# A change to a kernel

A Trainium2 kernel in raw Bass. Each change is traced through the code before it is run; then its result is given, and at the end why.

## The kernel

This version passes the check below.

~~~python
from contextlib import ExitStack
import concourse.bass as bass
from concourse import mybir
F32 = mybir.dt.float32
F32R = mybir.dt.float32r
I32 = mybir.dt.int32
I16 = mybir.dt.int16
U32 = mybir.dt.uint32
ALU = mybir.AluOpType
ACT = mybir.ActivationFunctionType
def bass_dlrm_tower(nc, gather_ids, xT_in, gather_table, small_ids, small_tables, w1_pairs, w1_dense, w2, params, out,
                    chunks, late):
    P = 128
    D = gather_table.shape[1]
    B = xT_in.shape[1]
    NL = len(chunks)
    TILES = B // P
    NT = 26 - (NL - late)
    FIRST_LATE = TILES // 2 if late else TILES
    NP = [(NT if t < FIRST_LATE else NT - late) // 2 for t in range(TILES)]
    FIRST_GATHER = [2 * sum(NP[:t]) for t in range(TILES + 1)]
    G = FIRST_GATHER[TILES]
    F = 27
    FS = 28
    SLOT = 32
    NS = P // SLOT
    NQ = P // NS
    HALF = (F - 1) // 2
    KP = w1_pairs.shape[0]
    NKP = w1_pairs.shape[1]
    H1 = w1_pairs.shape[2]
    H2 = w2.shape[2]
    J1, J2 = H1 // P, H2 // P
    QC = 8
    NCH = NQ // QC
    SC = QC * NS
    NB = TILES * NCH
    GB = 4
    RING = 24
    KMAX = max(chunks)
    NPAIR = NL // 2
    CHUNKS = [max(chunks[2 * j:2 * j + 2]) for j in range(NPAIR)]
    FULL = NPAIR - late // 2
    COLS = [B if j < FULL else B // TILES * (TILES - FIRST_LATE) for j in range(NPAIR)]
    TAB, HB, RAW, OH = 4, 4, 3, 8
    HK = chunks[0] // 2
    WARM = 16
    LAG = 3
    EARLY = 2 * FULL - LAG
    LAST = TILES - 1
    assert chunks[0] == chunks[1] == OH and F <= FS <= SLOT
    def batch_gathers(n):
        t, c = n // NCH, n % NCH
        return list(range(FIRST_GATHER[t] + (c * NP[t] + 1) // 2, FIRST_GATHER[t] + ((c + 1) * NP[t] + 1) // 2))
    batch_of = {g: n for n in range(NB) for g in batch_gathers(n)}
    def batch_copies(n):
        t = n // NCH
        blocks = [2 * (g - FIRST_GATHER[t]) + h for g in batch_gathers(n) for h in range(2)]
        return [(c, at[0] % NP[t], len(at), at[0] - blocks[0])
                for c in range(NCH) for at in [[b for b in blocks if b // NP[t] == c]] if at]
    def onehots_before(j):
        return sum(CHUNKS[:j])
    def onehots_made(j, k):
        return onehots_before(j) + k + 1 + CHUNKS[0]
    with ExitStack() as ctx:
        def sb(name, shape, dt=F32):
            return ctx.enter_context(nc.sbuf_tensor(name, shape, dt))
        def psum(name, shape):
            return ctx.enter_context(nc.psum_tensor(name, shape, F32))
        def sem(name):
            return ctx.enter_context(nc.semaphore(name))
        ids_sb = sb("ids_sb", [P, 2, G], I32)
        row_ids = sb("row_ids", [P, G], I32)
        rows = sb("rows", [P, RING, D])
        small_ids_sb = sb("small_ids_sb", [P, RAW, 2 * B], I16)
        table_sb = sb("table_sb", [P, TAB, KMAX, D])
        table_hi = sb("table_hi", [P, HB, KMAX, D], F32R)
        table_lo = sb("table_lo", [P, HB, KMAX, D], F32R)
        onehot = sb("onehot", [P, OH, 2 * B], F32R)
        row_no_i = sb("row_no_i", [P, KMAX], I32)
        row_no = sb("row_no", [P, KMAX])
        ident = sb("ident", [P, P])
        featT = sb("featT", [P, TILES, NQ, NS, FS])
        xT = sb("xT", [P, TILES, P])
        gramT = sb("gramT", [P, 2, F + HALF, SLOT])
        pairs = sb("pairs", [P, 2, F, HALF])
        pairsT = sb("pairsT", [P, 2, NKP, P])
        w1p_sb = sb("w1p_sb", [P, NKP, H1])
        w1d_sb = sb("w1d_sb", [P, 2, H1])
        w2_sb = sb("w2_sb", [P, J1, H2])
        par_sb = sb("par_sb", [P, J1 + J2 + J2])
        h1T = sb("h1T", [P, 2, J1, P])
        h2T = sb("h2T", [P, 2, J2, P])
        y_sb = sb("y_sb", [1, P, TILES])
        w1x = w1d_sb[:, 0, :]
        tr_ps = psum("tr_ps", [P, 2, GB, P])
        gram_ps = psum("gram_ps", [P, 2, NQ, SLOT])
        mlp_ps = psum("mlp_ps", [P, 2, 512])
        ids_in, x_in, w1p_in, w1d_in, w2_in, par_in = map(sem, (
            "ids_in", "x_in", "w1p_in", "w1d_in", "w2_in", "par_in"))
        first_ids_in, first_half_in = sem("first_ids_in"), sem("first_half_in")
        row_ids_ready, x_stored = sem("row_ids_ready"), sem("x_stored")
        rows_in = [sem(f"rows_in_{n}") for n in range(NB)]
        ident_zero, ident_ready = sem("ident_zero"), sem("ident_ready")
        w1x_ready = sem("w1x_ready")
        table_in = [sem(f"table_in_{i}") for i in range(NL)]
        small_ids_in = [sem(f"small_ids_in_{j}") for j in range(NPAIR)]
        iota_done, row_no_ready = sem("iota_done"), sem("row_no_ready")
        hi_ready, lo_ready, onehot_made = sem("hi_ready"), sem("lo_ready"), sem("onehot_made")
        onehot_used, lookup_stored = sem("onehot_used"), sem("lookup_stored")
        tr_done, tr_stored = sem("tr_done"), sem("tr_stored")
        gram_done = sem("gram_done")
        gramT_ready, pairs_ready = sem("gramT_ready"), sem("pairs_ready")
        pairsT_done, pairsT_ready = sem("pairsT_done"), sem("pairsT_ready")
        h1_done, h1_ready = sem("h1_done"), sem("h1_ready")
        h2_done, h2_ready = sem("h2_done"), sem("h2_ready")
        y_done, y_ready, y_out = sem("y_done"), sem("y_ready"), sem("y_out")
        def bank(n):
            half = slice(n % 2 * (NQ // 2), (n % 2 + 1) * (NQ // 2))
            return gram_ps[:, n // 2, half, :].rearrange("p q f -> p (q f)")
        def h1_block(t, j):
            if t == LAST:
                return (tr_ps[:, 0, 0, :], tr_ps[:, 1, 0, :], bank(0)[:, 0:P], bank(1)[:, 0:P])[j]
            return mlp_ps[:, j % 2, (j // 2) * P:(j // 2 + 1) * P]
        def pairs_block(t, c):
            if t == LAST:
                return (mlp_ps[0:KP, 1, 0:P], bank(2)[0:KP, 0:P], bank(3)[0:KP, 0:P])[c]
            return mlp_ps[0:KP, 1, c * P:(c + 1) * P]
        def accumulator(j, of):
            if j >= FULL:
                return mlp_ps[:, of, 0:COLS[j]]
            return bank(2 * (j % 2) + of)
        def batch_in_lookup(j, k):
            half = 2 * j + (k + 1) // (CHUNKS[j] // 2) - 1
            if (k + 1) % (CHUNKS[j] // 2) == 0 and half >= LAG:
                return half - LAG
            return None
        block = ctx.enter_context(nc.Block())
        @block.sync
        def _(sp):
            def pair_ids(j, columns):
                if j >= RAW:
                    sp.wait_ge(onehot_made, onehots_made(j - RAW, CHUNKS[j - RAW] - 1))
                first, count = columns.start, columns.stop - columns.start
                every = bass.AP(small_ids.tensor, small_ids[j:j + 1, :].offset + first, [[0, P], [1, count]])
                sp.dma_start(small_ids_sb[:, j % RAW, columns], every).then_inc(
                    first_ids_in if columns.start == 0 and j == 0 else small_ids_in[j], 16)
            def small_table(i, ks):
                if i >= TAB:
                    sp.wait_ge(lo_ready, i - TAB + 1)
                first = sum(chunks[:i])
                sp.dma_start(table_sb[:, i % TAB, ks, :],
                             small_tables[:, first + ks.start:first + ks.stop, :]).then_inc(
                    first_half_in if ks.stop < chunks[i] else table_in[i], 16)
            sp.dma_start(ids_sb[:, :, :], gather_ids).then_inc(ids_in, 16)
            pair_ids(0, slice(0, B))
            small_table(0, slice(0, HK))
            small_table(0, slice(HK, chunks[0]))
            pair_ids(0, slice(B, 2 * B))
            small_table(1, slice(0, chunks[1]))
            pair_ids(1, slice(0, 2 * COLS[1]))
            small_table(2, slice(0, chunks[2]))
            sp.dma_start(xT[:, :, :], xT_in.rearrange("d (t p) -> d t p", t=TILES)).then_inc(x_in, 16)
            small_table(3, slice(0, chunks[3]))
            for j in range(2, NPAIR):
                pair_ids(j, slice(0, 2 * COLS[j]))
                small_table(2 * j, slice(0, chunks[2 * j]))
                small_table(2 * j + 1, slice(0, chunks[2 * j + 1]))
            sp.dma_start(par_sb[:, :], params).then_inc(par_in, 16)
            sp.dma_start(w1d_sb[:, :, :], w1_dense).then_inc(w1d_in, 16)
            sp.dma_start(w1p_sb[0:KP, :, :], w1_pairs).then_inc(w1p_in, 16)
            sp.dma_start(w2_sb[:, :, :], w2).then_inc(w2_in, 16)
            sp.wait_ge(y_ready, TILES)
            sp.dma_start(out.rearrange("(a p t) o -> a p (t o)", a=1, t=TILES), y_sb[:, :, :]).then_inc(y_out, 16)
            sp.wait_ge(y_out, 16)
        @block.gpsimd
        def _(pool):
            nc.gpsimd.memset(ident[:, :], 0.0).then_inc(ident_zero, 1)
            pool.wait_ge(ident_zero, 1)
            nc.gpsimd.affine_select(out=ident[:, :], in_=ident[:, :], compare_op=ALU.not_equal, fill=1.0,
                                    base=0, pattern=[[-1, P]], channel_multiplier=1).then_inc(ident_ready, 1)
            nc.gpsimd.iota(row_no_i[:, :], pattern=[[P, KMAX]], base=0, channel_multiplier=1).then_inc(iota_done, 1)
            pool.wait_ge(row_ids_ready, 1)
            for g in range(G):
                if g >= RING and (g == RING or batch_of[g - RING] != batch_of[g - RING - 1]):
                    pool.wait_ge(tr_done, batch_of[g - RING] + 1)
                pool.indirect_dma_start(
                    out=rows[:, g % RING, :], out_offset=None, in_=gather_table,
                    in_offset=bass.IndirectOffsetOnAxis(ap=row_ids[:, g:g + 1].bitcast(U32), axis=0),
                ).then_inc(rows_in[batch_of[g]], 16)
        @block.scalar
        def _(act):
            def features(n):
                act.wait_ge(tr_done, n + 1)
                t, bank_columns = n // NCH, tr_ps[:, n % 2, :, :].rearrange("d g p -> d (g p)")
                for c, pair, count, at in batch_copies(n):
                    src = bank_columns[:, at * 2 * SC:(at + count) * 2 * SC]
                    dst = featT[:, t, c * QC:(c + 1) * QC, :, 1 + 2 * pair:1 + 2 * (pair + count)]
                    last = nc.scalar.copy(dst.rearrange("d q s (j u) -> d (q s) j u", u=2),
                                          src.rearrange("d (j s u) -> d s j u", j=count, u=2))
                last.then_inc(tr_stored, 1)
            def hidden1(t):
                if t >= 2:
                    act.wait_ge(h2_done, J2 * (t - 1))
                for j in range(J1):
                    act.wait_ge(h1_done, t * J1 + j + 1)
                    nc.scalar.activation(h1T[:, t % 2, j, :], h1_block(t, j), ACT.Relu,
                                         bias=par_sb[:, j:j + 1]).then_inc(h1_ready, 1)
            def hidden2(t):
                if t >= 2:
                    act.wait_ge(y_done, t - 1)
                for j in range(J2):
                    act.wait_ge(h2_done, t * J2 + j + 1)
                    nc.scalar.activation(h2T[:, t % 2, j, :], mlp_ps[:, j, 0:P], ACT.Relu,
                                         bias=par_sb[:, J1 + j:J1 + j + 1]).then_inc(h2_ready, 1)
            def result(t):
                act.wait_ge(y_done, t + 1)
                nc.scalar.copy(y_sb[0:1, :, t], mlp_ps[0:1, 0, 0:P]).then_inc(y_ready, 1)
            def high_part(i, ks):
                act.wait_ge(first_half_in if ks.stop < chunks[i] else table_in[i], 16)
                if i >= HB:
                    act.wait_ge(onehot_used, onehots_before((i - HB) // 2 + 1))
                nc.scalar.copy(table_hi[:, i % HB, ks, :], table_sb[:, i % TAB, ks, :]).then_inc(hi_ready, 1)
            def store_lookups(j):
                act.wait_ge(onehot_used, onehots_before(j + 1))
                if j < FULL:
                    src = gram_ps[:, j % 2, :, :].rearrange("d (i q) f -> d (q f) i", i=2)
                    dst = featT[:, :, :, :, 1 + NT + 2 * j:3 + NT + 2 * j]
                else:
                    src = mlp_ps[:, 0:2, 0:COLS[j]].rearrange("d i b -> d b i")
                    dst = featT[:, FIRST_LATE:TILES, :, :, 1 + NT - late:1 + NT]
                nc.scalar.copy(dst.rearrange("d t q s i -> d (t q s) i"), src).then_inc(lookup_stored, 1)
            high_part(0, slice(0, HK))
            high_part(0, slice(HK, chunks[0]))
            for i in range(1, 4):
                high_part(i, slice(0, chunks[i]))
            act.wait_ge(x_in, 16)
            nc.scalar.copy(featT[:, :, :, :, 0].rearrange("d t q s -> d t s q"),
                           xT[:, :, :].rearrange("d t (s q) -> d t s q", s=NS)).then_inc(x_stored, 1)
            for j in range(1, FULL):
                if j + 1 < NPAIR:
                    for i in (2 * j + 2, 2 * j + 3):
                        high_part(i, slice(0, chunks[i]))
                store_lookups(j - 1)
                for k in range(CHUNKS[j]):
                    n = batch_in_lookup(j, k)
                    if n is not None:
                        features(n)
            store_lookups(FULL - 1)
            features(7)
            if late:
                store_lookups(NPAIR - 1)
            act.wait_ge(par_in, 16)
            features(8)
            hidden1(0)
            features(9)
            hidden2(0)
            result(0)
            features(10)
            hidden1(1)
            features(11)
            hidden2(1)
            features(12)
            result(1)
            features(13)
            hidden1(2)
            features(14)
            hidden2(2)
            result(2)
            features(15)
            for c in range(NKP):
                act.wait_ge(pairsT_done, NKP * LAST + c + 1)
                nc.scalar.copy(pairsT[0:KP, LAST % 2, c, :], pairs_block(LAST, c)).then_inc(pairsT_ready, 1)
            hidden1(LAST)
            hidden2(LAST)
            result(LAST)
        @block.vector
        def _(dve):
            def arrange_pairs(t):
                dve.wait_ge(gram_done, NCH * (t + 1))
                src = gram_ps[:, t % 2, :, :].rearrange("p q g -> p g q")
                nc.vector.transpose(gramT[:, t % 2, 0:F, :], src[:, 0:F, :]).then_inc(gramT_ready, 1)
                dve.wait_ge(gramT_ready, 2 * t + 1)
                if t >= 2:
                    dve.wait_ge(pairsT_done, NKP * (t - 1))
                flat = gramT[:, t % 2, :, :].rearrange("p g f -> p (g f)")
                FC = F // NKP
                for c in range(NKP):
                    if c > 0:
                        dve.wait_ge(gramT_ready, 2 * t + 2)
                    diag = bass.AP(flat.tensor, flat.offset + SLOT + c * FC * (SLOT + 1),
                                   [list(flat.ap[0]), [SLOT + 1, FC], [SLOT, HALF]])
                    nc.vector.tensor_copy(pairs[:, t % 2, c * FC:(c + 1) * FC, :], diag).then_inc(pairs_ready, 1)
                    if c == 0:
                        nc.vector.transpose(gramT[:, t % 2, F:F + HALF, :], src[:, 0:HALF, :]).then_inc(gramT_ready, 1)
            def pairs_turned(t):
                if t >= 2:
                    dve.wait_ge(h1_done, J1 * (t - 1))
                for c in range(NKP):
                    dve.wait_ge(pairsT_done, NKP * (t + 1))
                    nc.vector.tensor_copy(pairsT[0:KP, t % 2, c, :], pairs_block(t, c)).then_inc(pairsT_ready, 1)
            def low_part(i):
                dve.wait_ge(hi_ready, i + 2)
                if i >= HB:
                    dve.wait_ge(onehot_used, onehots_before((i - HB) // 2 + 1))
                nc.vector.tensor_tensor(table_lo[:, i % HB, 0:chunks[i], :], table_sb[:, i % TAB, 0:chunks[i], :],
                                        table_hi[:, i % HB, 0:chunks[i], :].bitcast(F32),
                                        ALU.subtract).then_inc(lo_ready, 1)
            def make_onehot(j, k, columns):
                n = onehots_before(j) + k
                if n >= OH:
                    dve.wait_ge(onehot_used, n - OH + 1)
                nc.vector.tensor_scalar(onehot[:, n % OH, columns], small_ids_sb[:, j % RAW, columns],
                                        row_no[:, k:k + 1], None, ALU.is_equal).then_inc(onehot_made, 1)
            def both_columns(j, k):
                return slice(0 if k < chunks[2 * j] else COLS[j], 2 * COLS[j] if k < chunks[2 * j + 1] else COLS[j])
            dve.wait_ge(ids_in, 16)
            nc.vector.tensor_tensor(row_ids[:, :], ids_sb[:, 0, :], ids_sb[:, 1, :],
                                    ALU.add).then_inc(row_ids_ready, 1)
            dve.wait_ge(iota_done, 1)
            nc.vector.tensor_copy(row_no[:, :], row_no_i[:, :]).then_inc(row_no_ready, 1)
            dve.wait_ge(row_no_ready, 1)
            dve.wait_ge(first_ids_in, 16)
            for k in range(OH):
                make_onehot(0, k, slice(0, B))
            low_part(0)
            dve.wait_ge(small_ids_in[0], 16)
            for k in range(OH):
                make_onehot(0, k, slice(B, 2 * B))
            low_part(1)
            low_part(2)
            low_part(3)
            for j in range(1, NPAIR):
                dve.wait_ge(small_ids_in[j], 16)
                for k in range(CHUNKS[j]):
                    make_onehot(j, k, both_columns(j, k))
                if j + 1 < NPAIR:
                    low_part(2 * j + 2)
                    low_part(2 * j + 3)
            dve.wait_ge(w1d_in, 16)
            nc.vector.tensor_tensor(w1x, w1d_sb[:, 0, :], w1d_sb[:, 1, :], ALU.add).then_inc(w1x_ready, 1)
            for t in range(TILES):
                arrange_pairs(t)
                if t < LAST:
                    pairs_turned(t)
        @block.tensor
        def _(pe):
            def turn_rows(n):
                gathers = batch_gathers(n)
                pe.wait_ge(rows_in[n], 16 * len(gathers))
                if n >= 2:
                    pe.wait_ge(tr_stored, n - 1)
                for i, g in enumerate(gathers):
                    last = nc.tensor.transpose(tr_ps[:, n % 2, i, :], rows[:, g % RING, :], ident[:, :])
                last.then_inc(tr_done, 1)
            def gram_chunk(t, c):
                pe.wait_ge(tr_stored, t * NCH + c + 1)
                if c == 0:
                    pe.wait_ge(lookup_stored, FULL if t < FIRST_LATE else NPAIR)
                if t >= 2 and c == 0:
                    pe.wait_ge(gramT_ready, 2 * (t - 1))
                for i in range(QC):
                    q = c * QC + i
                    for j in range(NS):
                        one_sample = featT[:, t, q, j, 0:F]
                        last = nc.tensor.matmul(gram_ps[SLOT * j:SLOT * j + F, t % 2, q, 0:F], one_sample, one_sample,
                                                start=True, stop=True)
                last.then_inc(gram_done, 1)
            def turn_pairs_chunk(t, c):
                if t == 0:
                    pe.wait_ge(lookup_stored, NPAIR)
                elif c == 0:
                    pe.wait_ge(h2_ready, J2 * t)
                flat = pairs[:, t % 2, :, :].rearrange("p f k -> p (f k)")
                pe.wait_ge(pairs_ready, NKP * t + c + 1)
                nc.tensor.transpose(pairs_block(t, c), flat[:, c * KP:(c + 1) * KP],
                                    ident[:, :]).then_inc(pairsT_done, 1)
            def turn_pairs(t):
                for c in range(NKP):
                    turn_pairs_chunk(t, c)
            def layer1_dense(t, j):
                nc.tensor.matmul(h1_block(t, j), w1x[:, j * P:(j + 1) * P], xT[:, t, :], start=True, stop=False)
            def layer1_pairs(t, j, c):
                last = nc.tensor.matmul(h1_block(t, j), w1p_sb[0:KP, c, j * P:(j + 1) * P],
                                        pairsT[0:KP, t % 2, c, :], start=False, stop=(c == NKP - 1))
                if c == NKP - 1:
                    last.then_inc(h1_done, 1)
            def layer1(t):
                pe.wait_ge(pairsT_ready, NKP * (t + 1))
                if t >= 1:
                    pe.wait_ge(y_ready, t)
                for j in range(J1):
                    if j >= 2:
                        pe.wait_ge(h1_ready, t * J1 + j - 1)
                    layer1_dense(t, j)
                    for c in range(NKP):
                        layer1_pairs(t, j, c)
            def layer1_last(t, c):
                pe.wait_ge(pairsT_ready, NKP * t + c + 1)
                for j in range(J1):
                    layer1_pairs(t, j, c)
            def layer2_product(t, j, c):
                last = nc.tensor.matmul(mlp_ps[:, j, 0:P], w2_sb[:, c, j * P:(j + 1) * P],
                                        h1T[:, t % 2, c, :], start=(c == 0), stop=(c == J1 - 1))
                if c == J1 - 1:
                    last.then_inc(h2_done, 1)
            def layer2(t):
                for j in range(J2):
                    pe.wait_ge(h1_ready, t * J1 + J1 - 1 + j)
                    for c in range(J1):
                        if j == 0 and c == J1 - 1:
                            pe.wait_ge(h1_ready, (t + 1) * J1)
                        layer2_product(t, j, c)
            def layer2_last(t):
                pe.wait_ge(y_ready, t)
                for c in range(J1):
                    pe.wait_ge(h1_ready, t * J1 + c + 1)
                    for j in range(J2):
                        layer2_product(t, j, c)
            def layer3(t):
                for c in range(J2):
                    pe.wait_ge(h2_ready, t * J2 + c + 1)
                    last = nc.tensor.matmul(mlp_ps[0:1, 0, 0:P], par_sb[:, J1 + J2 + c:J1 + J2 + c + 1],
                                            h2T[:, t % 2, c, :], start=(c == 0), stop=(c == J2 - 1))
                last.then_inc(y_done, 1)
            def keep_busy(count):
                for i in range(count):
                    nc.tensor.matmul(mlp_ps[:, 1, 0:P], ident[:, :], ident[:, :], start=True, stop=True)
            def lookup_product(j, k, part, of):
                i = 2 * j + of
                n = onehots_before(j) + k
                first = part is table_hi and k == 0
                final = part is table_lo and k == chunks[i] - 1
                return nc.tensor.matmul(accumulator(j, of), part[:, i % HB, k, :],
                                        onehot[:, n % OH, of * COLS[j]:(of + 1) * COLS[j]], start=first, stop=final)
            def rows_between(j, k):
                n = batch_in_lookup(j, k)
                if n is not None:
                    turn_rows(n)
            def first_lookups():
                for k in range(OH):
                    if k in (0, HK):
                        pe.wait_ge(hi_ready, 1 if k == 0 else 2)
                    pe.wait_ge(onehot_made, k + 1)
                    lookup_product(0, k, table_hi, 0)
                pe.wait_ge(lo_ready, 1)
                for k in range(OH):
                    lookup_product(0, k, table_lo, 0)
                pe.wait_ge(hi_ready, 3)
                for k in range(OH):
                    pe.wait_ge(onehot_made, OH + k + 1)
                    lookup_product(0, k, table_hi, 1)
                pe.wait_ge(lo_ready, 2)
                for k in range(OH):
                    lookup_product(0, k, table_lo, 1).then_inc(onehot_used, 1)
            def lookups(j, ks):
                if j >= 2 and ks.start == 0:
                    pe.wait_ge(lookup_stored, j - 1)
                for k in range(ks.start, ks.stop):
                    pe.wait_ge(lo_ready, 2 * j + 2)
                    pe.wait_ge(onehot_made, onehots_made(j, k))
                    for of in range(2):
                        if k < chunks[2 * j + of]:
                            lookup_product(j, k, table_hi, of)
                            last = lookup_product(j, k, table_lo, of)
                    last.then_inc(onehot_used, 1)
                    if j < FULL:
                        rows_between(j, k)
            def late_lookups(first, end):
                if late:
                    lookups(NPAIR - 1, slice(first, end))
            pe.wait_ge(ident_ready, 1)
            keep_busy(WARM)
            first_lookups()
            for j in range(1, FULL):
                lookups(j, slice(0, CHUNKS[j]))
            late_lookups(0, 3)
            turn_rows(7)
            pe.wait_ge(x_stored, 1)
            gram_chunk(0, 0)
            late_lookups(3, 4)
            gram_chunk(0, 1)
            late_lookups(4, 5)
            gram_chunk(0, 2)
            late_lookups(5, 6)
            gram_chunk(0, 3)
            late_lookups(6, 7)
            gram_chunk(1, 0)
            late_lookups(7, 8)
            gram_chunk(1, 1)
            late_lookups(8, CHUNKS[NPAIR - 1])
            turn_rows(8)
            turn_pairs(0)
            gram_chunk(1, 2)
            pe.wait_ge(w1x_ready, 1)
            pe.wait_ge(w1p_in, 16)
            layer1(0)
            turn_rows(9)
            gram_chunk(1, 3)
            pe.wait_ge(w2_in, 16)
            layer2(0)
            gram_chunk(2, 0)
            pe.wait_ge(par_in, 16)
            layer3(0)
            turn_pairs(1)
            turn_rows(10)
            gram_chunk(2, 1)
            layer1(1)
            turn_rows(11)
            gram_chunk(2, 2)
            layer2(1)
            gram_chunk(2, 3)
            turn_rows(12)
            layer3(1)
            gram_chunk(3, 0)
            turn_rows(13)
            turn_pairs(2)
            gram_chunk(3, 1)
            layer1(2)
            turn_rows(14)
            layer2(2)
            gram_chunk(3, 2)
            layer3(2)
            turn_rows(15)
            keep_busy(3)
            gram_chunk(3, 3)
            pe.wait_ge(gramT_ready, 2 * LAST)
            for j in range(J1):
                layer1_dense(LAST, j)
            turn_pairs_chunk(LAST, 0)
            turn_pairs_chunk(LAST, 1)
            layer1_last(LAST, 0)
            turn_pairs_chunk(LAST, 2)
            layer1_last(LAST, 1)
            layer1_last(LAST, 2)
            layer2_last(LAST)
            layer3(LAST)
def kernel(**inputs):
    import numpy as np
    import concourse.bacc as bacc
    from concourse.bass_utils import run_bass_kernel_spmd
    P = 128
    NT = 26
    SMALL, LATE = 10, 0
    LARGE = NT - SMALL + LATE
    F = NT + 1
    HALF = (F - 1) // 2
    dense = np.asarray(inputs["r_dense_features"])
    B, D = dense.shape
    TILES = B // P
    w1 = np.asarray(inputs["W_top1"])
    H1 = w1.shape[1]
    H2 = inputs["W_top2"].shape[1]
    by_size = sorted(range(NT), key=lambda f: inputs[f"tbl_{f}"].shape[0])
    small, large = by_size[:SMALL], sorted(by_size[SMALL:]) + by_size[SMALL - LATE:SMALL]
    slots = [0] + [1 + f for f in large + small[:SMALL - LATE]]
    place = np.zeros((F, F), np.int64)
    iu, ju = np.triu_indices(F, k=1)
    place[iu, ju] = place[ju, iu] = D + np.arange(len(iu))
    order = np.array([place[slots[f], slots[(f + k) % F]] for f in range(F) for k in range(1, HALF + 1)])
    KP = F * HALF // 3
    w1_pairs = w1[order].reshape(3, KP, H1).transpose(1, 0, 2)
    w1_dense = np.stack([w1[0:D], w1[D + len(iu):]], axis=1)
    w2 = np.asarray(inputs["W_top2"]).reshape(-1, P, H2).transpose(1, 0, 2)
    params = np.concatenate([np.asarray(inputs[k]).reshape(-1, P).T for k in ("b_top1", "b_top2", "W_top3")], axis=1)
    ids = np.asarray(inputs["ids"])
    xT = dense.reshape(P, TILES, D).transpose(2, 1, 0).reshape(D, B)
    by_table = ids[:, small].astype(np.int16).reshape(4, 32, TILES, SMALL).transpose(3, 2, 1, 0).reshape(SMALL, B)
    if LATE:
        by_table[SMALL - LATE] = np.concatenate([by_table[SMALL - LATE, B // 2:], by_table[SMALL - LATE + 1, B // 2:]])
    small_ids = by_table.reshape(SMALL // 2, 2 * B)
    sizes = [inputs[f"tbl_{f}"].shape[0] for f in large]
    first_row = np.concatenate([[0], np.cumsum(sizes)[:-1]]).astype(np.int32)
    columns = []
    for t in range(TILES):
        NP = (LARGE if t < TILES // 2 else LARGE - LATE) // 2
        p, i = np.meshgrid(np.arange(P), np.arange(2 * NP), indexing="ij")
        of_group, block = p % 64 // 2, 2 * i + p // 64
        group, feature = block // NP, 2 * (block % NP) + p % 2
        sample = ((of_group % 4) * 32 + group * 8 + of_group // 4) * TILES + t
        columns.append(np.stack([ids[:, large][sample, feature], first_row[feature]], axis=1))
    gather_ids = np.concatenate(columns, axis=2)
    gather_table = np.concatenate([np.asarray(inputs[f"tbl_{f}"]) for f in large], axis=0)
    chunks = [-(-inputs[f"tbl_{f}"].shape[0] // P) for f in small]
    padded = [np.pad(np.asarray(inputs[f"tbl_{f}"]), ((0, k * P - inputs[f"tbl_{f}"].shape[0]), (0, 0)))
              for f, k in zip(small, chunks)]
    small_tables = np.concatenate([a.reshape(k, P, D).transpose(1, 0, 2) for a, k in zip(padded, chunks)], axis=1)
    data = {"gather_ids": gather_ids, "small_ids": small_ids, "xT": xT, "gather_table": gather_table,
            "small_tables": small_tables, "w1_pairs": w1_pairs, "w1_dense": w1_dense, "w2": w2, "params": params}
    nc = bacc.Bacc("TRN2", target_bir_lowering=False, num_devices=1)
    arrays, aps = {}, {}
    for name, a in data.items():
        a = np.ascontiguousarray(a)
        arrays[f"in_{name}"] = a
        aps[name] = nc.dram_tensor(f"in_{name}", a.shape, mybir.dt.from_np(a.dtype), kind="ExternalInput").ap()
    out = nc.dram_tensor("out_y", (B, 1), F32, kind="ExternalOutput").ap()
    bass_dlrm_tower(nc, aps["gather_ids"], aps["xT"], aps["gather_table"], aps["small_ids"], aps["small_tables"],
                    aps["w1_pairs"], aps["w1_dense"], aps["w2"], aps["params"], out, chunks, LATE)
    r = run_bass_kernel_spmd(nc, [arrays], core_ids=[0])
    return r.results[0]["out_y"]
~~~

## The check

Each version is built for the chip and then run in the instruction-level simulator with its race detector on. The run must end, and the outputs must be finite and agree with the reference within bounds. A version can fail by a data race, a semaphore race, a deadlock, NaN or inf, wrong values, a read of memory that it has not written, or a refusal by the build. The simulator fills memory that was never written with NaN and refuses most reads of bytes that still belong to an earlier tile.

## Change 1, to the kernel above

~~~diff
--- before.py
+++ after.py
@@ -9,18 +9,17 @@
 ALU = mybir.AluOpType
 ACT = mybir.ActivationFunctionType
 def bass_dlrm_tower(nc, gather_ids, xT_in, gather_table, small_ids, small_tables, w1_pairs, w1_dense, w2, params, out,
-                    chunks, late):
+                    chunks):
     P = 128
     D = gather_table.shape[1]
     B = xT_in.shape[1]
     NL = len(chunks)
     TILES = B // P
-    NT = 26 - (NL - late)
-    FIRST_LATE = TILES // 2 if late else TILES
-    NP = [(NT if t < FIRST_LATE else NT - late) // 2 for t in range(TILES)]
-    FIRST_GATHER = [2 * sum(NP[:t]) for t in range(TILES + 1)]
-    G = FIRST_GATHER[TILES]
-    F = 27
+    G = gather_ids.shape[2]
+    GT = G // TILES
+    NP = GT // 2
+    NT = 2 * NP
+    F = NT + NL + 1
     FS = 28
     SLOT = 32
     NS = P // SLOT
@@ -34,34 +33,30 @@
     QC = 8
     NCH = NQ // QC
     SC = QC * NS
-    NB = TILES * NCH
     GB = 4
     RING = 24
     KMAX = max(chunks)
     NPAIR = NL // 2
-    CHUNKS = [max(chunks[2 * j:2 * j + 2]) for j in range(NPAIR)]
-    FULL = NPAIR - late // 2
-    COLS = [B if j < FULL else B // TILES * (TILES - FIRST_LATE) for j in range(NPAIR)]
+    PAIR_OF = list(range(NPAIR)) + [NPAIR - 1]
+    NJOB = len(PAIR_OF)
+    CHUNKS = [max(chunks[2 * j:2 * j + 2]) for j in PAIR_OF]
+    COLS = [B] * (NPAIR - 1) + [B // 2, B // 2]
+    FIRST_COL = [0] * NPAIR + [B]
+    TILES_OF = [slice(0, TILES)] * (NPAIR - 1) + [slice(0, TILES // 2), slice(TILES // 2, TILES)]
     TAB, HB, RAW, OH = 4, 4, 3, 8
     HK = chunks[0] // 2
-    WARM = 16
-    LAG = 3
-    EARLY = 2 * FULL - LAG
+    WARM, LATE_WARM = 12, 8
     LAST = TILES - 1
-    assert chunks[0] == chunks[1] == OH and F <= FS <= SLOT
-    def batch_gathers(n):
-        t, c = n // NCH, n % NCH
-        return list(range(FIRST_GATHER[t] + (c * NP[t] + 1) // 2, FIRST_GATHER[t] + ((c + 1) * NP[t] + 1) // 2))
-    batch_of = {g: n for n in range(NB) for g in batch_gathers(n)}
-    def batch_copies(n):
-        t = n // NCH
-        blocks = [2 * (g - FIRST_GATHER[t]) + h for g in batch_gathers(n) for h in range(2)]
-        return [(c, at[0] % NP[t], len(at), at[0] - blocks[0])
-                for c in range(NCH) for at in [[b for b in blocks if b // NP[t] == c]] if at]
+    assert chunks[0:4] == [OH] * 4 and F <= FS <= SLOT
+    BATCHES = [list(range(n * GT // NCH, (n + 1) * GT // NCH)) for n in range(TILES * NCH)]
+    BATCHES = BATCHES[:-1] + [BATCHES[-1][:-1], BATCHES[-1][-1:]]
+    NB = len(BATCHES)
+    batch_of = {g: n for n in range(NB) for g in BATCHES[n]}
+    assert GT % NCH == 0
     def onehots_before(j):
         return sum(CHUNKS[:j])
     def onehots_made(j, k):
-        return onehots_before(j) + k + 1 + CHUNKS[0]
+        return onehots_before(j) + k + 1 + CHUNKS[0] + CHUNKS[1]
     with ExitStack() as ctx:
         def sb(name, shape, dt=F32):
             return ctx.enter_context(nc.sbuf_tensor(name, shape, dt))
@@ -127,14 +122,9 @@
                 return (mlp_ps[0:KP, 1, 0:P], bank(2)[0:KP, 0:P], bank(3)[0:KP, 0:P])[c]
             return mlp_ps[0:KP, 1, c * P:(c + 1) * P]
         def accumulator(j, of):
-            if j >= FULL:
+            if j >= NPAIR:
                 return mlp_ps[:, of, 0:COLS[j]]
-            return bank(2 * (j % 2) + of)
-        def batch_in_lookup(j, k):
-            half = 2 * j + (k + 1) // (CHUNKS[j] // 2) - 1
-            if (k + 1) % (CHUNKS[j] // 2) == 0 and half >= LAG:
-                return half - LAG
-            return None
+            return bank(2 * (j % 2) + of)[:, 0:COLS[j]]
         block = ctx.enter_context(nc.Block())
         @block.sync
         def _(sp):
@@ -158,12 +148,12 @@
             small_table(0, slice(HK, chunks[0]))
             pair_ids(0, slice(B, 2 * B))
             small_table(1, slice(0, chunks[1]))
-            pair_ids(1, slice(0, 2 * COLS[1]))
+            pair_ids(1, slice(0, 2 * B))
             small_table(2, slice(0, chunks[2]))
+            small_table(3, slice(0, chunks[3]))
             sp.dma_start(xT[:, :, :], xT_in.rearrange("d (t p) -> d t p", t=TILES)).then_inc(x_in, 16)
-            small_table(3, slice(0, chunks[3]))
             for j in range(2, NPAIR):
-                pair_ids(j, slice(0, 2 * COLS[j]))
+                pair_ids(j, slice(0, 2 * B))
                 small_table(2 * j, slice(0, chunks[2 * j]))
                 small_table(2 * j + 1, slice(0, chunks[2 * j + 1]))
             sp.dma_start(par_sb[:, :], params).then_inc(par_in, 16)
@@ -192,13 +182,11 @@
         def _(act):
             def features(n):
                 act.wait_ge(tr_done, n + 1)
-                t, bank_columns = n // NCH, tr_ps[:, n % 2, :, :].rearrange("d g p -> d (g p)")
-                for c, pair, count, at in batch_copies(n):
-                    src = bank_columns[:, at * 2 * SC:(at + count) * 2 * SC]
-                    dst = featT[:, t, c * QC:(c + 1) * QC, :, 1 + 2 * pair:1 + 2 * (pair + count)]
-                    last = nc.scalar.copy(dst.rearrange("d q s (j u) -> d (q s) j u", u=2),
-                                          src.rearrange("d (j s u) -> d s j u", j=count, u=2))
-                last.then_inc(tr_stored, 1)
+                t, c = BATCHES[n][0] // GT, BATCHES[n][0] % GT * NCH // GT
+                first, count = BATCHES[n][0] % (GT // NCH), len(BATCHES[n])
+                src = tr_ps[:, n % 2, 0:count, :].rearrange("d g (h s u) -> d s (g h) u", h=2, u=2)
+                dst = featT[:, t, c * QC:(c + 1) * QC, :, 1 + 4 * first:1 + 4 * (first + count)]
+                nc.scalar.copy(dst.rearrange("d q s (j u) -> d (q s) j u", u=2), src).then_inc(tr_stored, 1)
             def hidden1(t):
                 if t >= 2:
                     act.wait_ge(h2_done, J2 * (t - 1))
@@ -223,33 +211,43 @@
                 nc.scalar.copy(table_hi[:, i % HB, ks, :], table_sb[:, i % TAB, ks, :]).then_inc(hi_ready, 1)
             def store_lookups(j):
                 act.wait_ge(onehot_used, onehots_before(j + 1))
-                if j < FULL:
-                    src = gram_ps[:, j % 2, :, :].rearrange("d (i q) f -> d (q f) i", i=2)
-                    dst = featT[:, :, :, :, 1 + NT + 2 * j:3 + NT + 2 * j]
+                if j < NPAIR:
+                    src = gram_ps[:, j % 2, :, :].rearrange("d (i q) f -> d (q f) i", i=2)[:, 0:COLS[j], :]
                 else:
                     src = mlp_ps[:, 0:2, 0:COLS[j]].rearrange("d i b -> d b i")
-                    dst = featT[:, FIRST_LATE:TILES, :, :, 1 + NT - late:1 + NT]
-                nc.scalar.copy(dst.rearrange("d t q s i -> d (t q s) i"), src).then_inc(lookup_stored, 1)
+                first = 1 + NT + 2 * PAIR_OF[j]
+                dst = featT[:, TILES_OF[j], :, :, first:first + 2].rearrange("d t q s i -> d (t q s) i")
+                nc.scalar.copy(dst, src).then_inc(lookup_stored, 1)
+            def both_parts(i):
+                high_part(i, slice(0, chunks[i]))
             high_part(0, slice(0, HK))
             high_part(0, slice(HK, chunks[0]))
-            for i in range(1, 4):
-                high_part(i, slice(0, chunks[i]))
+            both_parts(1)
+            both_parts(2)
+            both_parts(3)
             act.wait_ge(x_in, 16)
             nc.scalar.copy(featT[:, :, :, :, 0].rearrange("d t q s -> d t s q"),
                            xT[:, :, :].rearrange("d t (s q) -> d t s q", s=NS)).then_inc(x_stored, 1)
-            for j in range(1, FULL):
-                if j + 1 < NPAIR:
-                    for i in (2 * j + 2, 2 * j + 3):
-                        high_part(i, slice(0, chunks[i]))
-                store_lookups(j - 1)
-                for k in range(CHUNKS[j]):
-                    n = batch_in_lookup(j, k)
-                    if n is not None:
-                        features(n)
-            store_lookups(FULL - 1)
+            both_parts(4)
+            both_parts(5)
+            store_lookups(0)
+            features(0)
+            features(1)
+            both_parts(6)
+            both_parts(7)
+            store_lookups(1)
+            features(2)
+            features(3)
+            both_parts(8)
+            both_parts(9)
+            store_lookups(2)
+            features(4)
+            features(5)
+            store_lookups(3)
+            features(6)
+            store_lookups(4)
             features(7)
-            if late:
-                store_lookups(NPAIR - 1)
+            store_lookups(5)
             act.wait_ge(par_in, 16)
             features(8)
             hidden1(0)
@@ -260,14 +258,15 @@
             hidden1(1)
             features(11)
             hidden2(1)
+            result(1)
             features(12)
-            result(1)
+            hidden1(2)
+            hidden2(2)
             features(13)
-            hidden1(2)
+            result(2)
             features(14)
-            hidden2(2)
-            result(2)
             features(15)
+            features(16)
             for c in range(NKP):
                 act.wait_ge(pairsT_done, NKP * LAST + c + 1)
                 nc.scalar.copy(pairsT[0:KP, LAST % 2, c, :], pairs_block(LAST, c)).then_inc(pairsT_ready, 1)
@@ -310,10 +309,12 @@
                 n = onehots_before(j) + k
                 if n >= OH:
                     dve.wait_ge(onehot_used, n - OH + 1)
-                nc.vector.tensor_scalar(onehot[:, n % OH, columns], small_ids_sb[:, j % RAW, columns],
-                                        row_no[:, k:k + 1], None, ALU.is_equal).then_inc(onehot_made, 1)
+                ids_of = small_ids_sb[:, PAIR_OF[j] % RAW, FIRST_COL[j] + columns.start:FIRST_COL[j] + columns.stop]
+                nc.vector.tensor_scalar(onehot[:, n % OH, columns], ids_of, row_no[:, k:k + 1], None,
+                                        ALU.is_equal).then_inc(onehot_made, 1)
             def both_columns(j, k):
-                return slice(0 if k < chunks[2 * j] else COLS[j], 2 * COLS[j] if k < chunks[2 * j + 1] else COLS[j])
+                first, second = chunks[2 * PAIR_OF[j]], chunks[2 * PAIR_OF[j] + 1]
+                return slice(0 if k < first else COLS[j], 2 * COLS[j] if k < second else COLS[j])
             dve.wait_ge(ids_in, 16)
             nc.vector.tensor_tensor(row_ids[:, :], ids_sb[:, 0, :], ids_sb[:, 1, :],
                                     ALU.add).then_inc(row_ids_ready, 1)
@@ -329,14 +330,20 @@
                 make_onehot(0, k, slice(B, 2 * B))
             low_part(1)
             low_part(2)
+            dve.wait_ge(small_ids_in[1], 16)
+            for k in range(OH):
+                make_onehot(1, k, slice(0, B))
             low_part(3)
-            for j in range(1, NPAIR):
-                dve.wait_ge(small_ids_in[j], 16)
+            for k in range(OH):
+                make_onehot(1, k, slice(B, 2 * B))
+            for j in range(2, NJOB):
+                if j < NPAIR:
+                    low_part(2 * j)
+                    dve.wait_ge(small_ids_in[j], 16)
                 for k in range(CHUNKS[j]):
+                    if j < NPAIR and k == 3:
+                        low_part(2 * j + 1)
                     make_onehot(j, k, both_columns(j, k))
-                if j + 1 < NPAIR:
-                    low_part(2 * j + 2)
-                    low_part(2 * j + 3)
             dve.wait_ge(w1d_in, 16)
             nc.vector.tensor_tensor(w1x, w1d_sb[:, 0, :], w1d_sb[:, 1, :], ALU.add).then_inc(w1x_ready, 1)
             for t in range(TILES):
@@ -346,7 +353,7 @@
         @block.tensor
         def _(pe):
             def turn_rows(n):
-                gathers = batch_gathers(n)
+                gathers = BATCHES[n]
                 pe.wait_ge(rows_in[n], 16 * len(gathers))
                 if n >= 2:
                     pe.wait_ge(tr_stored, n - 1)
@@ -354,9 +361,9 @@
                     last = nc.tensor.transpose(tr_ps[:, n % 2, i, :], rows[:, g % RING, :], ident[:, :])
                 last.then_inc(tr_done, 1)
             def gram_chunk(t, c):
-                pe.wait_ge(tr_stored, t * NCH + c + 1)
+                pe.wait_ge(tr_stored, t * NCH + c + 1 if t * NCH + c + 2 < NB else NB)
                 if c == 0:
-                    pe.wait_ge(lookup_stored, FULL if t < FIRST_LATE else NPAIR)
+                    pe.wait_ge(lookup_stored, NPAIR if t < TILES // 2 else NJOB)
                 if t >= 2 and c == 0:
                     pe.wait_ge(gramT_ready, 2 * (t - 1))
                 for i in range(QC):
@@ -368,7 +375,7 @@
                 last.then_inc(gram_done, 1)
             def turn_pairs_chunk(t, c):
                 if t == 0:
-                    pe.wait_ge(lookup_stored, NPAIR)
+                    pe.wait_ge(lookup_stored, NJOB)
                 elif c == 0:
                     pe.wait_ge(h2_ready, J2 * t)
                 flat = pairs[:, t % 2, :, :].rearrange("p f k -> p (f k)")
@@ -427,16 +434,12 @@
                 for i in range(count):
                     nc.tensor.matmul(mlp_ps[:, 1, 0:P], ident[:, :], ident[:, :], start=True, stop=True)
             def lookup_product(j, k, part, of):
-                i = 2 * j + of
+                i = 2 * PAIR_OF[j] + of
                 n = onehots_before(j) + k
                 first = part is table_hi and k == 0
                 final = part is table_lo and k == chunks[i] - 1
                 return nc.tensor.matmul(accumulator(j, of), part[:, i % HB, k, :],
                                         onehot[:, n % OH, of * COLS[j]:(of + 1) * COLS[j]], start=first, stop=final)
-            def rows_between(j, k):
-                n = batch_in_lookup(j, k)
-                if n is not None:
-                    turn_rows(n)
             def first_lookups():
                 for k in range(OH):
                     if k in (0, HK):
@@ -453,50 +456,64 @@
                 pe.wait_ge(lo_ready, 2)
                 for k in range(OH):
                     lookup_product(0, k, table_lo, 1).then_inc(onehot_used, 1)
-            def lookups(j, ks):
-                if j >= 2 and ks.start == 0:
-                    pe.wait_ge(lookup_stored, j - 1)
-                for k in range(ks.start, ks.stop):
-                    pe.wait_ge(lo_ready, 2 * j + 2)
+            def second_lookups(of):
+                pe.wait_ge(lo_ready, 3 + of)
+                for k in range(OH):
+                    pe.wait_ge(onehot_made, (2 + of) * OH + k + 1)
+                    lookup_product(1, k, table_hi, of)
+                    last = lookup_product(1, k, table_lo, of)
+                    if of == 1:
+                        last.then_inc(onehot_used, 1)
+            def lookups(j, first, end):
+                if j >= 2 and first == 0:
+                    pe.wait_ge(lo_ready, 2 * PAIR_OF[j] + 2)
+                    if j < NPAIR:
+                        pe.wait_ge(lookup_stored, j - 1)
+                for k in range(first, end):
                     pe.wait_ge(onehot_made, onehots_made(j, k))
                     for of in range(2):
-                        if k < chunks[2 * j + of]:
+                        if k < chunks[2 * PAIR_OF[j] + of]:
                             lookup_product(j, k, table_hi, of)
                             last = lookup_product(j, k, table_lo, of)
                     last.then_inc(onehot_used, 1)
-                    if j < FULL:
-                        rows_between(j, k)
-            def late_lookups(first, end):
-                if late:
-                    lookups(NPAIR - 1, slice(first, end))
             pe.wait_ge(ident_ready, 1)
             keep_busy(WARM)
             first_lookups()
-            for j in range(1, FULL):
-                lookups(j, slice(0, CHUNKS[j]))
-            late_lookups(0, 3)
-            turn_rows(7)
+            second_lookups(0)
+            turn_rows(0)
+            second_lookups(1)
+            turn_rows(1)
+            for j in range(2, NPAIR - 1):
+                lookups(j, 0, CHUNKS[j] // 2)
+                turn_rows(2 * j - 2)
+                lookups(j, CHUNKS[j] // 2, CHUNKS[j])
+                turn_rows(2 * j - 1)
+            lookups(4, 0, 5)
+            turn_rows(6)
+            lookups(4, 5, CHUNKS[4])
+            lookups(5, 0, 3)
             pe.wait_ge(x_stored, 1)
             gram_chunk(0, 0)
-            late_lookups(3, 4)
+            lookups(5, 3, 4)
             gram_chunk(0, 1)
-            late_lookups(4, 5)
+            lookups(5, 4, 5)
             gram_chunk(0, 2)
-            late_lookups(5, 6)
+            lookups(5, 5, 6)
             gram_chunk(0, 3)
-            late_lookups(6, 7)
+            turn_rows(7)
+            lookups(5, 6, 7)
             gram_chunk(1, 0)
-            late_lookups(7, 8)
+            lookups(5, 7, 8)
             gram_chunk(1, 1)
-            late_lookups(8, CHUNKS[NPAIR - 1])
+            lookups(5, 8, CHUNKS[5])
             turn_rows(8)
+            gram_chunk(1, 2)
             turn_pairs(0)
-            gram_chunk(1, 2)
+            gram_chunk(1, 3)
             pe.wait_ge(w1x_ready, 1)
             pe.wait_ge(w1p_in, 16)
             layer1(0)
             turn_rows(9)
-            gram_chunk(1, 3)
             pe.wait_ge(w2_in, 16)
             layer2(0)
             gram_chunk(2, 0)
@@ -510,26 +527,28 @@
             gram_chunk(2, 2)
             layer2(1)
             gram_chunk(2, 3)
+            layer3(1)
             turn_rows(12)
-            layer3(1)
             gram_chunk(3, 0)
+            turn_pairs(2)
+            layer1(2)
+            layer2(2)
             turn_rows(13)
-            turn_pairs(2)
             gram_chunk(3, 1)
-            layer1(2)
+            layer3(2)
+            keep_busy(2)
             turn_rows(14)
-            layer2(2)
             gram_chunk(3, 2)
-            layer3(2)
+            keep_busy(LATE_WARM)
             turn_rows(15)
-            keep_busy(3)
+            turn_rows(16)
             gram_chunk(3, 3)
             pe.wait_ge(gramT_ready, 2 * LAST)
             for j in range(J1):
                 layer1_dense(LAST, j)
             turn_pairs_chunk(LAST, 0)
+            layer1_last(LAST, 0)
             turn_pairs_chunk(LAST, 1)
-            layer1_last(LAST, 0)
             turn_pairs_chunk(LAST, 2)
             layer1_last(LAST, 1)
             layer1_last(LAST, 2)
@@ -541,8 +560,8 @@
     from concourse.bass_utils import run_bass_kernel_spmd
     P = 128
     NT = 26
-    SMALL, LATE = 10, 0
-    LARGE = NT - SMALL + LATE
+    SMALL = 10
+    LARGE = NT - SMALL
     F = NT + 1
     HALF = (F - 1) // 2
     dense = np.asarray(inputs["r_dense_features"])
@@ -552,8 +571,8 @@
     H1 = w1.shape[1]
     H2 = inputs["W_top2"].shape[1]
     by_size = sorted(range(NT), key=lambda f: inputs[f"tbl_{f}"].shape[0])
-    small, large = by_size[:SMALL], sorted(by_size[SMALL:]) + by_size[SMALL - LATE:SMALL]
-    slots = [0] + [1 + f for f in large + small[:SMALL - LATE]]
+    small, large = by_size[:SMALL], sorted(by_size[SMALL:])
+    slots = [0] + [1 + f for f in large + small]
     place = np.zeros((F, F), np.int64)
     iu, ju = np.triu_indices(F, k=1)
     place[iu, ju] = place[ju, iu] = D + np.arange(len(iu))
@@ -565,21 +584,17 @@
     params = np.concatenate([np.asarray(inputs[k]).reshape(-1, P).T for k in ("b_top1", "b_top2", "W_top3")], axis=1)
     ids = np.asarray(inputs["ids"])
     xT = dense.reshape(P, TILES, D).transpose(2, 1, 0).reshape(D, B)
-    by_table = ids[:, small].astype(np.int16).reshape(4, 32, TILES, SMALL).transpose(3, 2, 1, 0).reshape(SMALL, B)
-    if LATE:
-        by_table[SMALL - LATE] = np.concatenate([by_table[SMALL - LATE, B // 2:], by_table[SMALL - LATE + 1, B // 2:]])
-    small_ids = by_table.reshape(SMALL // 2, 2 * B)
+    by_table = ids[:, small].astype(np.int16).reshape(4, 32, TILES, SMALL).transpose(3, 2, 1, 0).reshape(-1, 2, B)
+    last_pair = by_table[-1].reshape(2, 2, B // 2).transpose(1, 0, 2).reshape(1, 2, B)
+    small_ids = np.concatenate([by_table[:-1], last_pair], axis=0).reshape(-1, 2 * B)
+    NP = LARGE // 2
+    p, t, i = np.meshgrid(np.arange(P), np.arange(TILES), np.arange(2 * NP), indexing="ij")
+    of_group, at = p % 64 // 2, 2 * i + p // 64
+    group, feature = at // NP, 2 * (at % NP) + p % 2
+    sample = ((of_group % 4) * 32 + group * 8 + of_group // 4) * TILES + t
     sizes = [inputs[f"tbl_{f}"].shape[0] for f in large]
     first_row = np.concatenate([[0], np.cumsum(sizes)[:-1]]).astype(np.int32)
-    columns = []
-    for t in range(TILES):
-        NP = (LARGE if t < TILES // 2 else LARGE - LATE) // 2
-        p, i = np.meshgrid(np.arange(P), np.arange(2 * NP), indexing="ij")
-        of_group, block = p % 64 // 2, 2 * i + p // 64
-        group, feature = block // NP, 2 * (block % NP) + p % 2
-        sample = ((of_group % 4) * 32 + group * 8 + of_group // 4) * TILES + t
-        columns.append(np.stack([ids[:, large][sample, feature], first_row[feature]], axis=1))
-    gather_ids = np.concatenate(columns, axis=2)
+    gather_ids = np.stack([ids[:, large][sample, feature], first_row[feature]], axis=1).reshape(P, 2, -1)
     gather_table = np.concatenate([np.asarray(inputs[f"tbl_{f}"]) for f in large], axis=0)
     chunks = [-(-inputs[f"tbl_{f}"].shape[0] // P) for f in small]
     padded = [np.pad(np.asarray(inputs[f"tbl_{f}"]), ((0, k * P - inputs[f"tbl_{f}"].shape[0]), (0, 0)))
@@ -595,6 +610,6 @@
         aps[name] = nc.dram_tensor(f"in_{name}", a.shape, mybir.dt.from_np(a.dtype), kind="ExternalInput").ap()
     out = nc.dram_tensor("out_y", (B, 1), F32, kind="ExternalOutput").ap()
     bass_dlrm_tower(nc, aps["gather_ids"], aps["xT"], aps["gather_table"], aps["small_ids"], aps["small_tables"],
-                    aps["w1_pairs"], aps["w1_dense"], aps["w2"], aps["params"], out, chunks, LATE)
+                    aps["w1_pairs"], aps["w1_dense"], aps["w2"], aps["params"], out, chunks)
     r = run_bass_kernel_spmd(nc, [arrays], core_ids=[0])
     return r.results[0]["out_y"]
~~~

### Trace

1. The diff, in order.
   - Constants: `late` goes; `GT`, `PAIR_OF`, `NJOB`, `FIRST_COL`, `TILES_OF`, `BATCHES` arrive; `COLS` and `NB` are redefined; `onehots_made` gains `CHUNKS[1]`.
   - `accumulator`: the split moves to `NPAIR`, and banks are cut to `COLS[j]`.
   - SP: `small_table(3)` goes before xT; full id rows are loaded.
   - ACT: new `features`, new `store_lookups`, an unrolled schedule, `features(16)`.
   - DVE: `FIRST_COL` in `make_onehot`; job 1 is made in halves; low parts are interleaved.
   - PE: `second_lookups`, `lookups(j, first, end)`, new waits in `gram_chunk` and `turn_pairs_chunk`, reordered tail, more `keep_busy`.
   - Host: `small_ids` regroups the last pair; `gather_ids` is built in one go.

2. Numbers: B=512, TILES=4, NCH=4, G=64, GT=16, NT=16, F=27. `BATCHES` has 15 batches of four gathers, then [60,61,62] and [63], so NB=17. Jobs are pairs 0,1,2,3,4,4 with COLS 512×4, 256, 256. The table sizes behind `assert chunks[0:4] == [OH] * 4` are not printed, nor is CHUNKS[5], which must reach at least 8 for the hand-cut `lookups(5, ...)`. Nothing printed contradicts either.

3. Does `features` place the rows? Batch 5 starts at gather 20: t=1, c=4*4//16=1, first=0, count=4. Source is (32, 8, 2), destination `1:17` over 8 q by 4 s is (32, 8, 2). Batch 15 writes columns 1:13; batch 16 (gather 63) has c=3, first=3 and writes 13:17. In the host, `at // NP` for i=4c..4c+3 is group c, and `of_group` gives s=%4, q=//4, which match. g stride 128 and h stride 64 merge. Layout agrees.

4. Are the last pair's ids right? `last_pair` becomes [A half 0, B half 0, A half 1, B half 1]. Job 4 reads columns 0:512 with COLS 256; job 5 adds `FIRST_COL` 512. The product for `of` takes `of*256:(of+1)*256`. Columns are t-major, so half 0 is tiles 0 and 1, which is `TILES_OF[4]`. Features go to 25:27 in both jobs. Consistent.

5. One-hot counts. DVE makes 8+8 for job 0 and 8+8 for job 1, then one per k. `onehots_made(2, 0)` is 16+1+16=33, correct. `second_lookups(of)` waits `(2 + of) * OH + k + 1`, i.e. 17 to 24, then 25 to 32, correct. SP `pair_ids(3)` waits 24, later than the 16 needed; `pair_ids(4)` waits 32, the end of pair 1's reads. Slot 1 then serves jobs 4 and 5 without another load.

6. Could a one-hot slot be overwritten early? Job 1's halves wait `onehot_used` k+1, raised by the last product of job 0 on slot k. Job 2, n=16+k, waits 9+k, raised in `second_lookups(1)` after both halves were read. The Trainium skill on TensorE says matmuls start and complete in program order, so the increment covers the `of=0` reads.

7. Table slots. low 4 and hi 4 wait used 8; 6 and 7 wait 16; 8 and 9 wait 16+CHUNKS[2]. Each is the end of the job that used the slot. Job 5 reuses tables 8 and 9 in slots 0 and 1, and no later table overwrites them. `lookups(5, ...)` waits lo_ready 10, right.

8. Is there a cycle in the lookup phase? `lookups(2)` needs lo_ready 6; `low_part(5)` sits after one-hots k=0..2, which wait used 9 to 11 from job 1. hi 5 on ACT waits used 8 and precedes `store_lookups(0)`. `features(1)` waits `turn_rows(1)`, before `lookups(2)`. `turn_rows(3)` needs tr_stored 2, given before `both_parts(6)`. `lookups(3)` needs lo 8 and stored 2: ACT does both_parts 6, 7 and `store_lookups(1)` with used 16 already there. `turn_rows(4)` and `turn_rows(5)` need features 2 and 3, which ACT runs next. `lookups(4)` needs lo 10 and stored 3: both_parts 8, 9 wait only for job 2. `turn_rows(6)` needs `features(4)`, whose rows were turned in job 3. Progress throughout.

9. PSUM around the lookups. Job 4 writes banks 0 and 1 of gram after stored 3 (job 2 read). Job 5 writes the two mlp banks, previously touched by PE's own warmups only. `gram_chunk(0, 0)` waits stored 5, so banks 0 and 1 are free of ACT's read, and tile 1's banks 2, 3 likewise. ACT's read of mlp is closed by `lookup_stored, NJOB` in `turn_pairs_chunk(0, c)` before PE writes mlp again. `store_lookups(5)` writes tiles 2, 3 only while PE reads 0, 1; tiles 2 and 3 wait NJOB.

10. Middle schedule. `turn_rows(7)` after `gram_chunk(0, 3)` needs tr_stored 6; features(5) comes before store 3. `features(7)` precedes `store_lookups(5)`; PE supplies batch 7 before `lookups(5, 6, 7)`. `turn_rows(8)` needs tr_stored 7 and `gram_chunk(1, 2)` 7: features(6) suffices. `gram_chunk(1, 3)` needs 8, already given before store 5. Its move after `turn_pairs(0)` delays nothing that tile 0 needs.

11. Tail cycle check: ACT runs features 12, hidden1(2), hidden2(2), features 13, result(2), 14, 15, 16. PE runs layer3(1), rows 12, gram(3,0) (tr_stored 13, after result(1)), turn_pairs(2), layer1(2) (y_ready 2), layer2(2), rows 13, gram(3,1) (14), layer3(2), rows 14, gram(3,2) (15), rows 15 (14), rows 16 (15), gram(3,3). The expression gives 17 for 3,3 because 17<17 is false, and 15 for 3,2. Matching orders, no cycle. Gathers 60..63 wait at most tr_done 10, so rows arrive.

12. Does `keep_busy` trample mlp bank 1? `keep_busy(2)` follows `layer3(2)`, which waited h2_ready 6, so ACT has read bank 1; pairs of tile 2 were copied before `layer1(2)`. ACT's concurrent result(2) reads bank 0. `keep_busy(LATE_WARM)` faces no new reader of bank 1.

13. The last tile. `layer1_dense(LAST)` uses both tr banks, freed by tr_stored 17, and banks 0, 1, freed by gramT_ready 6. `turn_pairs_chunk(LAST, 1)` writes bank 2 after pairs_ready 11, and that copy waited gramT_ready 8, so DVE has finished with tile 3's banks. Moving `layer1_last(LAST, 0)` ahead only waits pairsT_ready 10, which ACT gives from chunk 0 alone. The accumulating blocks and transposes occupy different banks, so no start flag clears an open group.

14. Nothing found fails. The riskiest new access is job 5 accumulating in the mlp banks while ACT later drains them; `pe.wait_ge(lookup_stored, NJOB)` closes it. The residual doubt is the unseen chunk counts. The forecast is a pass.

Verdict before the run: it passes the check (chance of passing: 91 in 100).

### Result

The version passed the check. It also gave the right result on a Trainium2 chip.

## Why change 1 passed

A near version failed with a data race:

~~~text
PsumBankConflict: PSUM bank conflict (core 0): DVE READ(mlp_ps) and the earlier PE WRITE(mlp_ps) both use PSUM bank 7, partitions 0-31, and nothing orders them: the earlier instruction is PE instruction #743 and engine DVE is only synchronized with PE instructions through #741.
Prior Instruction I-1566 :  PE Matmult out=[dt.float32@mlp_ps_set+512:[[1024, 128], [1, 128]]] in=[dt.float32@ident_set:[[128, 128], [1, 128]], dt.float32@ident_set:[[128, 128], [1, 128]]] start_tensor_calc=True stop_tensor_calc=True tile_size=(128, 128) tile_position=(0, 0) 
[cut]
~~~

From that version to this one:

~~~diff
--- before.py
+++ after.py
@@ -532,5 +532,4 @@
             gram_chunk(3, 0)
             turn_pairs(2)
-            keep_busy(2)
             layer1(2)
             layer2(2)
~~~

`keep_busy` writes `mlp_ps[:, 1, 0:P]`. For tiles before the last, `pairs_block(t, 0)` is the same columns of the same bank, which DVE copies out in `pairs_turned`. With two banks for `tr_ps` and four for `gram_ps`, this is the message's bank 7.

The near version puts `keep_busy(2)` right after `turn_pairs(2)`. `keep_busy` has no wait, so its matmuls can write while DVE still reads the pair blocks. The message names a DVE read of `mlp_ps`, and the earlier PE write at `mlp_ps_set+512` has `ident_set` for both operands, which fits `keep_busy`. DVE waits `pairsT_done` 9, raised by PE's transposes, so it is synchronized only through an earlier PE instruction.

Here the next PE writer of that bank after `turn_pairs(2)` is `layer1(2)`, which opens with `pe.wait_ge(pairsT_ready, NKP * (t + 1))`, 9 for t=2: all three copies are done. The remaining `keep_busy(2)` follows `layer3(2)`, whose `h2_ready` waits show that ACT has read the hidden blocks; `result(2)` reads only bank index 0.

The PSUM page of the Trainium skill states the rule: two engines on one bank and quadrant at once collide, whatever the address. The near version on a chip: not run.

The trace in hindsight. Step 12 decided it. It asks whether `keep_busy` tramples mlp bank 1 and closes the pair copies with "pairs of tile 2 were copied before `layer1(2)`": `pairsT_ready` 9, the wait that the near version's extra `keep_busy(2)` stands ahead of. Step 14 names job 5's mlp accumulation as riskiest, whereas the near failure sat at step 12's place.

Step 10's last clause is loose: `gram_chunk(1, 3)` now stands ahead of `layer1(0)` in PE's order, so it can hold tile 0 back in time, though its wait is already met. The counts 33, 17 to 32, tr_stored 17, gramT_ready 6 and 8, pairs_ready 11 and pairsT_ready 10 recompute.

Step 2 left the chunk sizes open, and step 12's h2_ready 6 takes J2 as 2, which no printed shape gives; the pass settles the chunk doubt for these inputs.

To carry over. When filler matmuls are placed in a PE schedule, list every other engine that still reads their target PSUM bank, and find the PE wait already passed that shows each read has finished.
